# A change to a kernel

A Trainium2 kernel in raw Bass. Each change is traced through the code before it is run; then its result is given, and at the end why.

## The inputs

From the reference program:

~~~python
kernel_name = 'mk_decoder_postln_d1_seqx_r4_3fc7e9'
~~~

The reference program's inputs, by name, type and shape:

~~~text
x: float32 [2, 1024, 256]
ctx_1024: float32 [2, 77, 256]
mask_BxS2_bf1: bool [2, 77]
L0_attn_w_qkv: float32 [256, 768]
L0_attn_w_out: float32 [256, 256]
L0_attn_bandha_gate: float32 [16, 8]
L0_xattn_Wq: float32 [256, 256]
L0_xattn_bq: float32 [256]
L0_xattn_Wk: float32 [256, 256]
L0_xattn_bk: float32 [256]
L0_xattn_Wv: float32 [256, 256]
L0_xattn_bv: float32 [256]
L0_xattn_Wo: float32 [256, 256]
L0_xattn_bo: float32 [256]
L0_ffn_router_w: float32 [256, 16]
L0_ffn_expert_bias: float32 [16]
L0_ffn_shared_w1: float32 [1, 256, 1024]
L0_ffn_shared_w2: float32 [1, 256, 1024]
L0_ffn_shared_w3: float32 [1, 1024, 256]
L0_ffn_routed_w1: float32 [16, 256, 256]
L0_ffn_routed_w2: float32 [16, 256, 256]
L0_ffn_routed_w3: float32 [16, 256, 256]
~~~

## The kernel

This version passes the check below. Parts that the changes do not touch are left out, as marked.

~~~python
from contextlib import ExitStack
import numpy as np
import concourse.bass as bass
from concourse import mybir
ALU = mybir.AluOpType
ACT = mybir.ActivationFunctionType
AX = mybir.AxisListType
F32 = mybir.dt.float32
BF16 = mybir.dt.bfloat16
I32 = mybir.dt.int32
U32 = mybir.dt.uint32
U16 = mybir.dt.uint16
U8 = mybir.dt.uint8
P = 128
B, S, D = 2, 1024, 256
TOK = B * S
HD = 16
SKV = 77
KD = D // P
CH = 512
NCH = TOK // CH
CPB = S // CH
GH = 4
NG = D // HD // GH
NN = B * NG
QT = S // P
TPC = CH // P
NT = TOK // P
FH = 1024
NE, RH, TOPK = 16, 256, 2
TILES = (TOPK * TOK + NE * (P - 1)) // P
EPS = 1e-5
SCALE = float(HD) ** -0.5
# ... lines 34 to 37 left out
ITEMS = 3
QUERY_PARTS = (0, 0, 0, 1, 1, 2)
KEY_PARTS = (0, 1, 2, 0, 1, 0)
STACK = len(QUERY_PARTS) * HD
# ... lines 42 to 66 left out
class Attention:
    def __init__(self, causal):
        self.causal = causal
        self.keys = P if causal else SKV
        if causal:
            self.units = []
            for i in range(QT):
                for kc in range(i // TPC + 1):
                    w = min(CH, (i + 1) * P - CH * kc)
                    per = CH // w
                    self.units += [(i, kc, h0, per, w) for h0 in range(0, GH, per)]
            order = ((0, 3, 1, 2), (0, 7, 1, 6, 5, 4, 2, 3))
            self.steps = [(c, j, max(0, j - TPC * c) * P) for c in range(CPB) for j in order[c]]
# ... lines 80 to 82 left out
        else:
            self.units = [(i, 0, 0, GH, SKV) for i in range(QT)]
            self.steps = [(c, 0, 0) for c in range(CPB)]
# ... lines 86 to 88 left out
        self.nu, self.ns = len(self.units), len(self.steps)
        self.last = [max(s for s, e in enumerate(self.steps) if e[0] == c) for c in range(CPB)]
        self.diagonal = [s for s, (c, j, _) in enumerate(self.steps) if causal and j >= TPC * c]
        self.top_row = STACK + self.extra
        self.max_rows, self.exp_rows = STACK + self.extra, STACK + self.extra + 3
    def units_of(self, s, quarter):
        if s >= self.unit_steps:
            return range(0)
        at = 4 * s + quarter
        return range(self.nu * at // (4 * self.unit_steps), self.nu * (at + 1) // (4 * self.unit_steps))
    def output_at(self, s, lag):
        return [(back, c) for back in (1, 0) for c in range(CPB) if self.last[c] + lag == s + self.ns * back]
SELF, CROSS = Attention(True), Attention(False)
def decoder_layer(nc, x, xT, ctxT, mask, w_qkv, gate_raw, gate_pick, phase, w_out, w_q, b_q, w_k, b_k, w_v, b_v,
                  w_o, b_o, router_w, expert_bias, sw1, sw2, sw3, rw1, rw2, rw3,
                  ident_f, ident_b, causal, before, out):
    q_parts_d = nc.dram_tensor("q_parts_d", [3, NN, GH * HD, S], BF16, kind="Internal").ap()
    k_parts_d = nc.dram_tensor("k_parts_d", [3, NN, GH * HD, S], BF16, kind="Internal").ap()
    xq_parts_d = nc.dram_tensor("xq_parts_d", [3, NN, GH * HD, S], BF16, kind="Internal").ap()
    xk_parts_d = nc.dram_tensor("xk_parts_d", [3, NN, GH * HD, SKV], BF16, kind="Internal").ap()
    o_self_d = nc.dram_tensor("o_self_d", [NN, P, S], F32, kind="Internal").ap()
    o_cross_d = nc.dram_tensor("o_cross_d", [NN, P, S], F32, kind="Internal").ap()
    slots_x_d = nc.dram_tensor("slots_x_d", [(TILES + 1) * P, D], F32, kind="Internal").ap()
    slots_y_d = nc.dram_tensor("slots_y_d", [TILES * P, D], F32, kind="Internal").ap()
    ctx = ExitStack()
    with ctx:
# ... lines 115 to 120 left out
        PS = ctx.enter_context(nc.psum_tensor("PS", [P, 8, CH], F32))
        feat_a = sb("feat_a", [P, KD, TOK])
        feat_b = sb("feat_b", [P, KD, TOK])
        rows = sb("rows", [P, NT, D])
# ... lines 125 to 129 left out
        def carve(region, key, shape, dt=F32, parts=P):
            words = int(np.prod(shape)) * (2 if dt == BF16 else 4) // 4
            at = used.get(key, 0)
# ... lines 133 to 142 left out
        rows_flat = rows[:].rearrange("p t d -> p (t d)")
        wqkv_s = carve(rows_flat, "rows", [KD, 3 * D])
        gate_rows = carve(rows_flat, "rows", [2, D])
        phase_s = carve(rows_flat, "rows", [S])
        mask_b = carve(rows_flat, "rows", [B * SKV])
        xk_rest = carve(rows_flat, "rows", [KD, B * SKV])
        bv_b = carve(rows_flat, "rows", [D])
# ... lines 150 to 152 left out
        probs = carve(region_r, "r", [4, GH, CH])
# ... lines 154 to 157 left out
        o_blk = carve(region_s, "s", [CPB, CH])
        o_nrm = carve(region_s, "s", [CPB, CH])
        o_rec = carve(region_s, "s", [CPB, CH // 32])
        xk_all = carve(region_s, "s", [NN, GH * SKV], BF16)
        xv_all = carve(region_s, "s", [NN, GH * HD])
        fill_row = carve(region_s, "s", [3, B * SKV], BF16, parts=1)
        v_all = feat_b[:].rearrange("p k t -> p (k t)").rearrange("p (n t r) -> p n t r", n=NN, t=QT)
        whole = carve(region_m, "m", [ITEMS, CH])
        rest = carve(region_m, "m", [ITEMS, CH])
        parts = carve(region_m, "m", [ITEMS, 3, CH], BF16)
# ... lines 168 to 177 left out
        gathered = region_r[:, 0:NT * TOPK * D].rearrange("p (t k d) -> p t k d", t=NT, k=TOPK)
# ... lines 179 to 181 left out
        shared = feat_a[:].rearrange("p k t -> p (k t)").rearrange("p (t d) -> p t d", d=D)
        hidT = carve(region_w, "w2", [4, CH])
        sil = carve(region_m, "m2", [2, CH])
        scores = carve(region_m, "m2", [NT, NE])
        select = carve(region_m, "m2", [NT, NE])
        best = carve(region_m, "m2", [TOPK, 2, NT])
        onehot = carve(region_m, "m2", [TOPK, NE, NT])
        picked = carve(region_m, "m2", [NE, NT])
        work = carve(region_m, "m2", [NE, NT])
        scan_keep = carve(region_m, "m2", [NE, NT])
        rev_e = carve(region_m, "m2", [NE])
        experts = carve(region_m, "m2", [4, NE])
        slots_f = carve(region_m, "m2", [TOPK, NT])
# ... lines 195 to 218 left out
        gates = sb("gates", [P, TOPK, NT])
        slots_u = sb("slots_u", [P, TOPK, NT], U32)
# ... lines 221 to 226 left out
        xT_in, oT_in, oxT_in = sems("xT_in", NCH), sems("oT_in", NCH), sems("oxT_in", NCH)
# ... lines 228 to 230 left out
        ctx_ready, ctx_step, v_ready, v_taken = map(sem, ("ctx_ready", "ctx_step", "v_ready", "v_taken"))
# ... lines 232 to 234 left out
        parts_stored = sems("parts_stored", ITEMS)
        set_up = sem("set_up")
        iota_ready = sem("iota_ready")
        class Signals:
            def __init__(self, a):
# ... lines 240 to 254 left out
                self.o_stored = sems(f"{a}_o_stored", CPB)
        class BlockSignals:
            def __init__(self, a):
                self.out_ready = sem(f"{a}_out_ready")
                self.added = sem(f"{a}_added")
# ... lines 260 to 266 left out
        ss, cs = Signals("self"), Signals("cross")
        n1, n2, n3 = BlockSignals("norm1"), BlockSignals("norm2"), BlockSignals("norm3")
# ... lines 269 to 273 left out
        scattered, gathered_in = sem("scattered"), sems("gathered_in", NCH)
        hid_ready, sil_done, hid_done, acc_ready, acc_taken, down_done = map(sem, (
            "hid_ready", "sil_done", "hid_done", "acc_ready", "acc_taken", "down_done"))
# ... lines 277 to 280 left out
        final_step, out_stored = sem("final_step"), sem("out_stored")
        block = ctx.enter_context(nc.Block())
        LOOPS = (NN - 2) // RING
        N_ITEMS = 4 * NCH
        @block.sync
        def _(sync):
# ... lines 287 to 289 left out
            sync.dma_start(wqkv_s, w_qkv.rearrange("(k p) n -> p k n", p=P)).then_inc(wqkv_in, 16)
            xT_v = xT.rearrange("(k p) t -> p k t", p=P)
            for n in range(NCH):
                sync.dma_start(feat_a[:, :, n * CH:(n + 1) * CH], xT_v[:, :, n * CH:(n + 1) * CH]).then_inc(xT_in[n], 16)
            for dst, src in ((idf[:], ident_f), (idb[:].bitcast(U16), ident_b), (causal_s[:].bitcast(U16), causal), (before_s[:], before)):
                sync.dma_start(dst, src).then_inc(ident_in, 16)
            def store_parts(it, n, m, dst_d, tile):
                sync.wait_ge(part3_ready, it + 1)
                b, c = divmod(n, CPB)
# ... lines 299 to 309 stand in the diff
                    for r0, r1, s0, count, copies in row_groups(order):
                        src = src_d[s0:s0 + count, bass.ds(n, 1)].rearrange("s o (d h) t -> s (o d) (h t)", d=HD)
                        if copies > 1:
                            src = src.to_broadcast([copies, HD, GH * S])
                        dst = st[r0 * HD:r1 * HD, p, :, :].rearrange("r h t -> r (h t)")
                        sync.dma_start(dst, src).then_inc(s.stacks_in[p], 16)
            def store_output(A, s, dst_d, n, c):
                sync.wait_ge(s.o_ready, CPB * (n + 1) + (c + 1))
                sync.sem_inc(sync_turn, 1)
                dst = dst_d[bass.ds(n, 1), :, c * CH:(c + 1) * CH].rearrange("o r t -> (o r) t")
                sync.dma_start(dst, o_nrm[:, c, :]).then_inc(s.o_stored[c], 16)
            def store_top_rows(A, s, n, p):
                sync.wait_ge(s.top_split, 3 * n + 3)
# ... lines 323 to 329 stand in the diff
                    if not last:
                        store_top_rows(A, s, n + 1, (p + 1) % RING)
                    if not A.causal:
                        store_output(A, s, dst_d, n, 0)
# ... lines 334 to 341 stand in the diff
                        n = RING * i + p
# ... lines 343 to 362 stand in the diff
                    g0 = NG * b + 2 * m
                    src = xk_parts[:, :, (B * m + b) * SKV:(B * m + b + 1) * SKV]
                    sync.dma_start(xk_parts_d[:, g0:g0 + 2, :, :].rearrange("s g r t -> (g r) s t"), src).then_inc(xk_stored, 16)
            sync.wait_ge(xk_stored, 16 * KD * B)
            sync.wait_ge(ones_rows, 2)
            for r, part in enumerate(KEY_PARTS):
                src = xk_parts_d[part].rearrange("n (d h) t -> d n (h t)", d=HD)
                sync.dma_start(xk_all[r * HD:(r + 1) * HD, :, :], src).then_inc(xk_in, 16)
            for r in range(3):
                for b in range(B):
                    src = fill_row[:, r, b * SKV:(b + 1) * SKV][:, None, :].to_broadcast([1, NG * GH, SKV])
                    dst = xk_all[STACK + r:STACK + r + 1, NG * b:NG * (b + 1), :].rearrange("o g (h t) -> o (g h) t", h=GH)
                    sync.dma_start(dst, src).then_inc(xk_in, 16)
# ... lines 376 to 387 stand in the diff
                sync.dma_start(dst, src.rearrange("(k p) n -> p k n", p=P)).then_inc(shared_w_in, 16)
            sync.dma_start(sw3_s, sw3.rearrange("(k p) n -> p k n", p=P)).then_inc(shared_w_in, 16)
            for q in range(4):
                e0, e1 = NE // 4 * q, NE // 4 * (q + 1)
                for w, src in enumerate((rw1, rw2)):
                    dst = w12_s[:, e0:e1, :, w * RH:(w + 1) * RH].rearrange("p e k n -> p (e k) n")
                    sync.dma_start(dst, src[e0:e1].rearrange("e (k p) n -> p (e k) n", p=P)).then_inc(routed_w_in[q], 16)
                dst = w3_s[:, e0:e1, :, :].rearrange("p e k n -> p (e k) n")
                sync.dma_start(dst, rw3[e0:e1].rearrange("e (k p) n -> p (e k) n", p=P)).then_inc(routed_w_in[q], 16)
            def load_slot(j, p):
                src = slots_x_d[bass.ds(j * P, P), :]
                sync.dma_start(xs_in[:, p, :], src).then_inc(slot_in[p], 16)
# ... lines 400 to 403 left out
            sync.wait_ge(scattered, 16 * TOPK * NT)
# ... lines 405 to 410 left out
            with sync.Fori(1, (TILES - 1) // 2) as i:
# ... lines 412 to 420 left out
            for n in range(NCH):
                sync.wait_ge(n3.normed, TPC * (n + 1))
                sync.dma_start(out_v[:, TPC * n:TPC * (n + 1), :], rows[:, TPC * n:TPC * (n + 1), :]).then_inc(out_stored, 16)
# ... lines 424 to 427 left out
        def _(pool):
# ... lines 429 to 435 left out
            def part3(it):
                r = it % ITEMS
                pool.wait_ge(part2_ready, it + 1)
                pool.tensor_tensor(parts[:, r, 2, :], rest[:, r, :], parts[:, r, 1, :], ALU.subtract).then_inc(part3_ready, 1)
            for it in range(N_ITEMS):
                part3(it)
            def stage(A, s, n, p):
                if A.causal:
                    src = v_all[:, bass.ds(n, 1), :, :].rearrange("p o t (h d) -> p (o t) h d", d=HD)
                    pool.tensor_copy(v_st[:, p, :, :, 0:HD], src).then_inc(s.staged, 1)
                else:
                    src = xv_all[:, bass.ds(n, 1), :].rearrange("p o (h d) -> p (o h) d", d=HD)
                    pool.tensor_copy(v_st[:, p, 0, :, 0:HD], src).then_inc(s.staged, 1)
                    keys = k_st[:, p, :, :].rearrange("p h t -> p (h t)")[:, 0:GH * SKV]
                    pool.tensor_copy(keys, xk_all[:, bass.ds(n, 1), :].rearrange("p o t -> p (o t)")).then_inc(s.staged, 1)
            def scale_output(s, n, c):
                pool.wait_ge(s.rec_ready, CPB * n + c + 1)
                blocks = o_blk[:, c, :].rearrange("p (q r) -> p q r", r=32)[:, :, 0:HD]
                rec = o_rec[:, c, :, None].to_broadcast([P, CH // 32, HD])
                pool.tensor_tensor(blocks, blocks, rec, ALU.mult).then_inc(s.o_scaled, 1)
            def self_attention(A, s):
# ... lines 457 to 471 left out
                with pool.Fori(0, LOOPS) as i:
# ... lines 473 to 476 left out
            def cross_attention(A, s):
# ... lines 478 to 482 left out
                with pool.Fori(0, LOOPS) as i:
# ... lines 484 to 491 left out
            pool.wait_ge(set_up, 6)
            self_attention(SELF, ss)
            for it in range(N_ITEMS, N_ITEMS + KD * NCH):
                part3(it)
            for n in range(NCH):
                pool.wait_ge(n1.turned_taken, KD * (n + 1))
                pool.wait_ge(small_in, SMALL)
                tiles = rows[:, TPC * n:TPC * (n + 1), :]
                pool.tensor_tensor(tiles, tiles, bo_b[:, None, :].to_broadcast([P, TPC, D]), ALU.add).then_inc(bias_added, 1)
            pool.wait_ge(xk_in, 16 * (len(KEY_PARTS) + 3 * B))
            cross_attention(CROSS, cs)
            pool.wait_ge(slots_ready, 1)
            pool.wait_ge(zeroed, 32)
            for t in range(NT):
                for k in range(TOPK):
                    pool.indirect_dma_start(out=slots_x_d, out_offset=bass.IndirectOffsetOnAxis(ap=slots_u[:, k, t:t + 1], axis=0),
                                            in_=rows[:, t, :], in_offset=None).then_inc(scattered, 16)
# ... lines 509 to 511 left out
            for t in range(NT):
                for k in range(TOPK):
                    pool.indirect_dma_start(out=gathered[:, t, k, :], out_offset=None, in_=slots_y_d,
                                            in_offset=bass.IndirectOffsetOnAxis(ap=slots_u[:, k, t:t + 1], axis=0)
                                            ).then_inc(gathered_in[t // TPC], 16)
        @block.scalar
        def _(act):
# ... lines 519 to 528 left out
            for dst, src in small:
                act.dma_start(dst, src).then_inc(small_in, 16)
            assert 16 * len(small) == SMALL
            act.wait_ge(set_up, 1)
# ... lines 533 to 537 left out
            for k in range(4):
                act.wait_ge(gate_ready, k + 1)
                act.activation(gate[:, k // 2, (k % 2) * CH:(k % 2 + 1) * CH], PS[:, k, :], ACT.Copy).then_inc(gate_out, 1)
            def part1(it):
                act.wait_ge(whole_ready, it + 1)
                if it >= ITEMS:
                    act.wait_ge(parts_stored[it % ITEMS], 16 * (it // ITEMS))
                act.activation(parts[:, it % ITEMS, 0, :], whole[:, it % ITEMS, :], ACT.Copy).then_inc(part1_ready, 1)
            def part2(it):
                act.wait_ge(rest_ready, it + 1)
                act.activation(parts[:, it % ITEMS, 1, :], rest[:, it % ITEMS, :], ACT.Copy).then_inc(part2_ready, 1)
            for n in range(NCH):
                b, c = divmod(n, CPB)
# ... lines 551 to 555 left out
                for v in range(2):
                    act.wait_ge(v_ready, 2 * n + v + 1)
                    for u in range(2):
                        ins = act.activation(v_all[:, NG * b:NG * (b + 1), TPC * c + 2 * v + u, :],
                                             PS[:, 4 + v, u * D:(u + 1) * D].rearrange("p (g r) -> p g r", g=NG), ACT.Copy)
                    ins.then_inc(v_taken, 1)
            act.wait_ge(v_ready, 2 * NCH)
            act.wait_ge(ctx_step, 13)
            act.dma_start(rows[:], x.rearrange("b (t p) d -> p (b t) d", p=P)).then_inc(rows_in, 16)
            def attention(A, s):
                def exponentials(n):
                    for st, (c, j, q0) in enumerate(A.steps):
                        act.wait_ge(s.values_done, A.ns * n + (st + 1))
                        for hp in range(2):
                            act.wait_ge(s.scores_ready, 2 * (A.ns * n + st) + hp + 1)
                            act.activation(probs[0:A.keys, st % A.slots, 2 * hp:2 * hp + 2, q0:CH],
                                           PS[0:A.keys, 2 + 2 * hp:4 + 2 * hp, q0:CH], ACT.Exp, scale=SCALE).then_inc(s.exp_done, 1)
                with act.Fori(0, LOOPS) as i:
                    for p in range(RING):
                        exponentials(RING * i + p)
                exponentials(NN - 2)
                exponentials(NN - 1)
            def norm(g, n):
                act.wait_ge(g.var_ready, n + 1)
                act.wait_ge(g.rstd_ready, n)
                act.activation(std[:], mean_var[:, :, 1], ACT.Sqrt, bias=eps_s[:]).then_inc(g.std_ready, 1)
            def take_turned(g, n):
                for k in range(KD):
                    act.wait_ge(g.turned, KD * n + k + 1)
                    act.activation(feat_b[:, k, n * CH:(n + 1) * CH], PS[:, 4 + k, :], ACT.Copy).then_inc(g.turned_taken, 1)
            attention(SELF, ss)
            for n in range(NCH + 1):
                if n < NCH:
                    norm(n1, n)
                if n:
                    take_turned(n1, n - 1)
                    it = N_ITEMS + KD * (n - 1)
# ... lines 593 to 596 left out
            attention(CROSS, cs)
            for n in range(NCH + 1):
                if n < NCH:
                    norm(n2, n)
                if n:
                    take_turned(n2, n - 1)
            act.wait_ge(logits_ready, 1)
            act.activation(scores, PS[:, 7, 0:NT * NE].rearrange("p (t e) -> p t e", e=NE), ACT.Sigmoid).then_inc(scores_done, 1)
            def shared_chunk(n):
                for h in range(FH // P):
                    act.wait_ge(hid_ready, 2 * (FH // P) * n + 2 * h + 1)
                    act.wait_ge(hid_done, (FH // P) * n + max(0, h - 1))
                    act.activation(sil[:, h % 2, :], PS[:, 2 * (h % 2), :], ACT.Silu).then_inc(sil_done, 1)
            for n in range(NCH // 2):
                shared_chunk(n)
            def slot_turn(j, p):
                act.wait_ge(slot_turned, j + 1)
                act.activation(xs_T[:, p, :], PS[:, p, 0:KD * P], ACT.Copy).then_inc(slot_T, 1)
            def slot_silu(j, p):
                act.wait_ge(slot_hid, j + 1)
                if not (isinstance(j, int) and j < 2):
                    act.wait_ge(slot_h, j - 1)
                act.activation(xs_sil[:, p, :], PS[:, 2 + p, 0:RH], ACT.Silu).then_inc(slot_sil, 1)
            act.wait_ge(acc_taken, 4 * NCH // 2)
            slot_turn(0, 0)
            for j in range(2):
                slot_turn(j + 1, (j + 1) % 2)
                slot_silu(j, j)
            with act.Fori(1, (TILES - 1) // 2) as i:
                for p in range(2):
                    slot_turn(2 * i + p + 1, 1 - p)
                    slot_silu(2 * i + p, p)
            slot_silu(TILES - 1, 0)
            with act.Fori(NCH // 2, NCH) as n:
                shared_chunk(n)
            for n in range(NCH):
                norm(n3, n)
        @block.tensor
        def _(pe):
            pe.wait_ge(gate_prod, 1)
            for k in range(4):
                pe.matmul(PS[:, k, :], gate_rows[:, 0, (k // 2) * P:(k // 2 + 1) * P],
                          phase_s[:, (k % 2) * CH:(k % 2 + 1) * CH], start=True, stop=True).then_inc(gate_ready, 1)
            pe.wait_ge(small_in, SMALL)
            for m in range(KD):
                for k in range(KD):
                    mm = pe.matmul(PS[:, 6, m * B * SKV:(m + 1) * B * SKV], wk_s[:, k, m * P:(m + 1) * P], ctxT_s[:, k, :],
                                   start=(k == 0), stop=(k == KD - 1))
# ... lines 645 to 652 left out
            for n in range(NCH):
                pe.wait_ge(xT_in[n], 16)
                for m in range(4):
                    if n:
                        pe.wait_ge(whole_ready, 4 * (n - 1) + m + 1)
                    for k in range(KD):
                        mm = pe.matmul(PS[:, m, :], wqkv_s[:, k, m * P:(m + 1) * P], feat_a[:, k, n * CH:(n + 1) * CH],
# ... lines 660 to 663 left out
                for v in range(2):
                    for u in range(2):
                        t0 = n * CH + (2 * v + u) * P
                        for k in range(KD):
                            mm = pe.matmul(PS[:, 4 + v, u * D:(u + 1) * D], feat_a[:, k, t0:t0 + P], wqkv_s[:, k, 2 * D:3 * D],
                                           start=(k == 0), stop=(k == KD - 1))
                    mm.then_inc(v_ready, 1)
            def attention(A, s):
# ... lines 672 to 678 left out
                def max_unit(n, p, k):
# ... lines 680 to 682 left out
                    for a in range(nh):
                        keys = (k_st[0:A.max_rows, p, h0 + a, kc * CH:kc * CH + w] if A.causal else
# ... lines 685 to 694 left out
                def scores(n, p, st, hp):
# ... lines 696 to 698 left out
                    for h in (2 * hp, 2 * hp + 1):
                        keys = (k_st[0:A.exp_rows, p, h, j * P:(j + 1) * P] if A.causal else
                                k_st[0:A.exp_rows, p, :, :].rearrange("p h t -> p (h t)")[:, h * SKV:(h + 1) * SKV])
                        mm = pe.matmul(PS[0:A.keys, 2 + h, q0:CH], keys,
                                       q_st[0:A.exp_rows, p, h, c * CH + q0:(c + 1) * CH], start=True, stop=True)
                    mm.then_inc(s.scores_ready, 1)
                def values(n, p, st, hp):
                    c, j, q0 = A.steps[st]
                    if hp == 0:
# ... lines 708 to 710 left out
                        if j == 0:
                            pe.wait_ge(s.staged, staged * (n + 1))
                            pe.wait_ge(s.o_taken, CPB * n + (c + 1))
                    for h in (2 * hp, 2 * hp + 1):
                        mm = pe.matmul(PS[32 * h:32 * h + 32, 6 + c, q0:CH], v_st[0:A.keys, p, j, h, :],
                                       probs[0:A.keys, st % A.slots, h, q0:CH], start=(j == 0), stop=(st == A.last[c]),
# ... lines 717 to 719 left out
                def pair(n, i, q):
# ... lines 721 to 729 left out
                    for st in range(A.ns):
# ... lines 731 to 733 left out
                        for hp in range(2):
                            if st >= A.lag:
                                values(n, p, st - A.lag, hp)
                            elif not first:
# ... lines 738 to 747 left out
                with pe.Fori(0, LOOPS) as i:
# ... lines 749 to 754 left out
            def out_projection(g, n, w, in_sems):
                pe.wait_ge(in_sems[n], 16 * KD)
                for t in range(TPC * n, TPC * (n + 1)):
                    if t >= TPC:
                        pe.wait_ge(g.added, t - TPC + 1)
                    for k in range(KD):
                        mm = pe.matmul(PS[:, t % TPC, 0:D], feat_a[:, k, t * P:(t + 1) * P], w[:, k, :],
                                       start=(k == 0), stop=(k == KD - 1))
                    mm.then_inc(g.out_ready, 1)
            def turn(g, n):
                for k in range(KD):
                    if n:
                        pe.wait_ge(g.turned_taken, KD * (n - 1) + k + 1)
                    for u in range(TPC):
                        t = TPC * n + u
                        pe.wait_ge(g.normed, t + 1)
                        mm = pe.transpose(PS[:, 4 + k, u * P:(u + 1) * P], rows[:, t, k * P:(k + 1) * P], idf[:])
                    mm.then_inc(g.turned, 1)
            pe.wait_ge(whole_ready, N_ITEMS)
# ... lines 774 to 776 left out
            pe.wait_ge(set_up, 6)
            attention(SELF, ss)
            pe.wait_ge(ss.o_taken, CPB * (NN + 1))
            for n in range(NCH + 1):
                if n < NCH:
                    out_projection(n1, n, wo_s, oT_in)
                if n:
                    turn(n1, n - 1)
                    pe.wait_ge(n1.turned_taken, KD * n)
                    for m in range(KD):
                        if n > 1:
                            pe.wait_ge(whole_ready, N_ITEMS + KD * (n - 2) + m + 1)
                        for k in range(KD):
                            mm = pe.matmul(PS[:, 6 + m, :], wq_s[:, k, m * P:(m + 1) * P], feat_b[:, k, (n - 1) * CH:n * CH],
                                           start=(k == 0), stop=(k == KD - 1))
                        mm.then_inc(projected, 1)
            pe.wait_ge(n1.added, NT)
            pe.wait_ge(whole_ready, N_ITEMS + KD * NCH)
            pe.wait_ge(xk_in, 16 * (len(KEY_PARTS) + 3 * B))
            pe.wait_ge(ones_rows, 4)
            attention(CROSS, cs)
            pe.wait_ge(cs.o_taken, CPB * (NN + 1))
            for n in range(NCH + 1):
                if n < NCH:
                    out_projection(n2, n, wxo_s, oxT_in)
# ... lines 802 to 809 left out
            pe.wait_ge(n2.added, NT)
            def count_tokens():
# ... lines 812 to 815 left out
                pe.matmul(PS[:, 7, NE * NT:2 * NE * NT], ones_s[:], flat, start=True, stop=True).then_inc(counts_ready, 1)
            count_tokens()
            def shared_chunk(n):
                hs = FH // P
                for h in range(hs + 1):
                    if h < hs:
                        pe.wait_ge(hid_done, hs * n + max(0, h - 1))
                        for w, ws in enumerate((sw1_s, sw2_s)):
                            for k in range(KD):
                                mm = pe.matmul(PS[:, 2 * (h % 2) + w, :], ws[:, k, h * P:(h + 1) * P],
                                               feat_b[:, k, bass.ds(n * CH, CH)], start=(k == 0), stop=(k == KD - 1))
                            mm.then_inc(hid_ready, 1)
                    if h:
                        pe.wait_ge(hid_done, hs * n + h)
                        if h == 1:
                            pe.wait_ge(acc_taken, TPC * n)
                        for u in range(TPC):
                            mm = pe.matmul(PS[:, 4 + u, 0:D], hidT[:, (h - 1) % 4, u * P:(u + 1) * P], sw3_s[:, h - 1, :],
                                           start=(h == 1), stop=(h == hs))
                        mm.then_inc(down_done, 1)
# ... lines 836 to 839 left out
            pe.wait_ge(acc_taken, TPC * NCH // 2)
# ... lines 841 to 907 left out
        def _(v):
            v.memset(ntop[:], 0.0).then_inc(set_up, 1)
            v.memset(tops[:], LOWEST).then_inc(set_up, 1)
            v.memset(eps_s[:], EPS).then_inc(set_up, 1)
            v.memset(k_st[STACK:STACK + 3], 1.0).then_inc(set_up, 1)
            v.memset(v_st[:], 0.0).then_inc(set_up, 1)
            v.wait_ge(set_up, 5)
            v.memset(v_st[:, :, :, :, HD:HD + 1], 1.0).then_inc(set_up, 1)
# ... lines 916 to 919 left out
            v.tensor_tensor(gate_rows[:, 0, :], gate_rows[:, 0, :], gate_rows[:, 1, :], ALU.mult).then_inc(gate_prod, 1)
# ... lines 921 to 923 left out
            for m in range(KD):
                v.tensor_scalar(xk_whole[:, m, :], PS[:, 6, m * B * SKV:(m + 1) * B * SKV], bk_s[:, m:m + 1], None,
                                ALU.add).then_inc(ctx_step, 1)
            v.wait_ge(ctx_step, 3)
            v.tensor_tensor(xk_whole, xk_whole, mask_b[:, None, :].to_broadcast([P, KD, B * SKV]), ALU.mult).then_inc(ctx_step, 1)
# ... lines 929 to 939 left out
            for b in range(B):
                v.tensor_tensor(xv_all[0:SKV, NG * b:NG * (b + 1), :], PS[0:SKV, 7, b * D:(b + 1) * D].rearrange("p (g r) -> p g r", g=NG),
                                bv_b[0:SKV].rearrange("p (g r) -> p g r", g=NG), ALU.add).then_inc(ctx_step, 1)
            for r in range(3):
                v.tensor_scalar(fill_row[:, r, :], mask_b[0:1], -1.0, FILL_PARTS[r], ALU.add, ALU.mult).then_inc(ctx_step, 1)
            def take_whole(it, make):
                r = it % ITEMS
                v.wait_ge(projected, it + 1)
                if it >= ITEMS:
                    v.wait_ge(part1_ready, it - ITEMS + 1)
                    v.wait_ge(rest_ready, it - ITEMS + 1)
                make(whole[:, r, :]).then_inc(whole_ready, 1)
            def take_rest(it):
                r = it % ITEMS
                v.wait_ge(part1_ready, it + 1)
                if it >= ITEMS:
                    v.wait_ge(part3_ready, it - ITEMS + 1)
# ... lines 957 to 972 left out
            def attention(A, s):
# ... lines 974 to 984 left out
                def split_tops(n):
                    v.wait_ge(s.unit_ready, ring_units * (n + 1))
                    v.wait_ge(s.top_rows_in, 48 * n)
                    src = PS[0:GH * QT, A.nu % 2, 0:P]
                    v.tensor_copy(ntop_p[:, 0, :], src).then_inc(s.top_split, 1)
                    v.wait_ge(s.top_split, 3 * n + 1)
                    v.tensor_tensor(ntop_r, src, ntop_p[:, 0, :], ALU.subtract).then_inc(s.unit_taken, 1)
# ... lines 992 to 995 left out
                def take_output(n, c):
                    v.wait_ge(s.values_done, A.slots + A.ns * n + A.last[c] + 1)
                    v.wait_ge(s.o_ready, CPB * n + (c + 1))
                    v.transpose(o_blk[:, c, :], PS[:, 6 + c, :]).then_inc(s.o_taken, 1)
                    v.wait_ge(s.o_taken, CPB * (n + 1) + c + 1)
                    v.reciprocal(o_rec[:, c, :], o_blk[:, c, HD:CH:32]).then_inc(s.rec_ready, 1)
                def give_output(n, c):
                    v.wait_ge(s.o_scaled, CPB * n + c + 1)
                    v.wait_ge(s.o_stored[c], 16 * (n + 1))
# ... lines 1005 to 1022 left out
                v.sem_inc(s.o_taken, CPB)
                v.sem_inc(s.o_ready, CPB)
# ... lines 1025 to 1029 left out
                with v.Fori(0, LOOPS) as i:
# ... lines 1031 to 1037 left out
            def moments(g, n):
                for u in range(TPC):
                    v.wait_ge(g.added, TPC * n + u + 1)
                    v.bn_stats(stats[:, u, :], rows[:, TPC * n + u, :]).then_inc(g.stat_step, 1)
                for u in range(TPC):
                    v.wait_ge(g.stat_step, 2 * TPC * n + u + 1)
                    v.bn_aggr(mean_var[:, u, :], stats[:, u, :]).then_inc(g.stat_step, 1)
                v.wait_ge(g.stat_step, 2 * TPC * (n + 1))
                v.sem_inc(g.var_ready, 1)
            def add_block(g, n):
                for u in range(TPC):
                    t = TPC * n + u
                    v.wait_ge(g.out_ready, t + 1)
                    v.tensor_tensor(rows[:, t, :], PS[:, u, 0:D], rows[:, t, :], ALU.add).then_inc(g.added, 1)
                moments(g, n)
            def normalise(g, n):
                v.wait_ge(g.std_ready, n + 1)
                v.reciprocal(rstd[:], std[:]).then_inc(g.rstd_ready, 1)
                v.wait_ge(g.rstd_ready, n + 1)
                for u in range(TPC):
                    t = TPC * n + u
                    v.tensor_scalar(rows[:, t, :], rows[:, t, :], mean_var[:, u, 0:1], rstd[:, u:u + 1],
                                    ALU.subtract, ALU.mult).then_inc(g.normed, 1)
            v.wait_ge(set_up, 6)
            v.wait_ge(zeroed, 32)
            attention(SELF, ss)
            v.wait_ge(ss.scores_ready, 2 * SELF.ns * NN)
            v.memset(q_st[STACK:STACK + 3], 1.0).then_inc(ones_rows, 1)
            v.wait_ge(ss.tops_ready, NN)
            v.memset(tops[:], LOWEST).then_inc(ones_rows, 1)
            v.wait_ge(rows_in, 16)
            for n in range(NCH + 1):
                if n < NCH:
                    add_block(n1, n)
                if n:
                    split(N_ITEMS + KD * (n - 1), [biased(m) for m in range(KD)])
                if n < NCH:
                    normalise(n1, n)
            v.wait_ge(ones_rows, 5)
            attention(CROSS, cs)
            for n in range(NCH):
                v.wait_ge(bias_added, n + 1)
                add_block(n2, n)
                normalise(n2, n)
# ... lines 1082 to 1091 left out
            v.tensor_scalar(rev_e, iota_e[:], -1.0, float(NE), ALU.mult, ALU.add).then_inc(route_step, 1)
            v.wait_ge(scores_done, 1)
            v.tensor_tensor(select, scores, ebias_b[:, None, :].to_broadcast([P, NT, NE]), ALU.add).then_inc(route_step, 1)
            steps += 5
            for k in range(TOPK):
# ... lines 1097 to 1100 left out
                v.tensor_tensor(by_token(work), select, best[:, k, 0, :, None].to_broadcast([P, NT, NE]),
# ... lines 1102 to 1104 left out
                v.tensor_tensor(by_token(work), by_token(work), rev_e[:, None, :].to_broadcast([P, NT, NE]),
                                ALU.mult).then_inc(route_step, 1)
# ... lines 1107 to 1111 left out
                v.tensor_tensor(by_token(onehot[:, k]), rev_e[:, None, :].to_broadcast([P, NT, NE]),
                                best[:, k, 1, :, None].to_broadcast([P, NT, NE]), ALU.is_equal).then_inc(route_step, 1)
                steps += 1
                if k == 0:
                    routed()
                    v.scalar_tensor_tensor(select, by_token(onehot[:, k]), LOWEST, select, ALU.mult, ALU.add).then_inc(route_step, 1)
                    steps += 1
            routed()
            v.tensor_tensor(picked, onehot[:, 0], onehot[:, 1], ALU.add).then_inc(counted, 1)
            for k in range(TOPK):
                v.tensor_tensor(by_token(work), by_token(onehot[:, k]), scores, ALU.mult).then_inc(route_step, 1)
                steps += 1
                routed()
                v.tensor_reduce(gates[:, k, :], by_token(work), AX.X, ALU.add).then_inc(route_step, 1)
# ... lines 1126 to 1128 left out
            before_n = PS[:, 7, 0:NE * NT].rearrange("p (e t) -> p e t", e=NE)
            in_tile = PS[:, 7, NE * NT:2 * NE * NT].rearrange("p (e t) -> p e t", e=NE)
            v.tensor_tensor_scan(work.rearrange("p e t -> p (e t)"), scan_keep.rearrange("p e t -> p (e t)"),
                                 PS[:, 7, NE * NT:2 * NE * NT], 0.0, ALU.mult, ALU.add).then_inc(route_step, 1)
            steps += 1
            routed()
            v.tensor_scalar(tiles_i[:], work[:, :, NT - 1], float(P - 1), None, ALU.add).then_inc(route_step, 1)
# ... lines 1136 to 1143 left out
            v.tensor_tensor_scan(experts[:, 1, :], experts[:, 3, :], experts[:, 0, :], 0.0, ALU.mult, ALU.add).then_inc(route_step, 1)
# ... lines 1145 to 1150 left out
            v.tensor_tensor(work, work, before_n, ALU.add).then_inc(route_step, 1)
# ... lines 1152 to 1154 left out
            v.scalar_tensor_tensor(work, experts[:, 2, :, None].to_broadcast([P, NE, NT]), float(P), work,
                                   ALU.mult, ALU.add).then_inc(route_step, 1)
            steps += 1
            for k in range(TOPK):
                routed()
                v.tensor_tensor(picked, onehot[:, k], work, ALU.mult).then_inc(route_step, 1)
                steps += 1
                routed()
                v.tensor_reduce(slots_f[:, k, :], by_token(picked), AX.X, ALU.add).then_inc(route_step, 1)
                steps += 1
            routed()
            v.tensor_copy(slots_u[:], slots_f).then_inc(slots_ready, 1)
            ended = xs_out[0:1].rearrange("p r n -> p (r n)")[:, 0:48 * NE].rearrange("p (j e) -> p j e", e=NE)
            v.tensor_tensor(ended, iota_t[:, :, None].to_broadcast([1, 48, NE]),
                            experts[0:1, 1, None, :].to_broadcast([1, 48, NE]), ALU.is_ge).then_inc(route_step, 1)
            steps += 1
            routed()
            v.tensor_reduce(tile_work, ended, AX.X, ALU.add).then_inc(route_step, 1)
            steps += 1
            routed()
            v.tensor_scalar(expert_of[:], tile_work, float(NE - 1), None, ALU.min).then_inc(expert_ready, 1)
            def shared_chunk(n):
                hs = FH // P
                for h in range(hs):
                    v.wait_ge(hid_ready, 2 * hs * n + 2 * h + 2)
                    v.wait_ge(sil_done, hs * n + h + 1)
                    v.wait_ge(down_done, hs * n + max(0, h - 3))
                    v.tensor_tensor(hidT[:, h % 4, :], sil[:, h % 2, :], PS[:, 2 * (h % 2) + 1, :], ALU.mult).then_inc(hid_done, 1)
                v.wait_ge(down_done, hs * (n + 1))
                v.sem_inc(vector_turn, 1)
                for u in range(TPC):
                    dst = shared[:, bass.ds(TPC * n + u, 1), :].rearrange("p o d -> p (o d)")
                    v.tensor_copy(dst, PS[:, 4 + u, 0:D]).then_inc(acc_taken, 1)
            for n in range(NCH // 2):
                shared_chunk(n)
            def multiply(i, p):
                j = 2 * i + p
                v.wait_ge(slot_sil, j + 1)
                if not (isinstance(j, int) and j < 2):
                    v.wait_ge(slot_hturned, j - 1)
                v.tensor_tensor(xs_h[:, p, :], xs_sil[:, p, :], PS[:, 2 + p, RH:2 * RH], ALU.mult).then_inc(slot_h, 1)
# ... lines 1196 to 1210 left out
            step(1, 1)
            with v.Fori(2, (TILES - 1) // 2) as i:
                for p in range(2):
                    step(i, p)
            i = (TILES - 1) // 2
            multiply(i, 0)
            take_slot(i - 1, 0)
            take_hidden(i - 1, 1)
# ... lines 1219 to 1241 stand in the diff
def _gate_rows(values):
    raw = np.zeros((P, D), values.dtype)
    pick = np.zeros((P, D), np.float32)
    row = 0
    for c, cycle in enumerate(TALA_CYCLES):
        for r in range(cycle):
            for h in range(c, _HEADS, len(TALA_CYCLES)):
                raw[row, HD * h:HD * (h + 1)] = values[h, r]
                pick[row, HD * h:HD * (h + 1)] = 1
# ... lines 1251 to 1253 left out
def _phase_rows():
    rows = np.zeros((P, S), np.float32)
    row = 0
    for cycle in TALA_CYCLES:
        for r in range(cycle):
            rows[row, r::cycle] = 1
            row += 1
    return rows
def _operands(inputs):
    g = {k: np.asarray(v) for k, v in inputs.items()}
# ... lines 1264 to 1283 left out
    return {k: np.ascontiguousarray(v) for k, v in ops.items()}
def kernel(**inputs):
# ... lines 1286 to 1290 left out
    for name, a in _operands(inputs).items():
# ... lines 1292 to 1297 left out
~~~

## The check

Each version is built for the chip and then run in the instruction-level simulator with its race detector on. The run must end, and the outputs must be finite and agree with the reference within bounds. A version can fail by a data race, a semaphore race, a deadlock, NaN or inf, wrong values, a read of memory that it has not written, or a refusal by the build. The simulator fills memory that was never written with NaN and refuses most reads of bytes that still belong to an earlier tile.

## Change 1, to the kernel above

~~~diff
--- before.py
+++ after.py
@@ -299,11 +299,9 @@
                 g0 = NG * b + 2 * tile
                 dst = dst_d[:, g0:g0 + 2, :, c * CH:(c + 1) * CH].rearrange("s g r t -> (g r) s t")
                 sync.dma_start(dst, parts[:, it % ITEMS, :, :]).then_inc(parts_stored[it % ITEMS], 16)
-            for n in range(NCH):
-                for m in range(4):
-                    store_parts(4 * n + m, n, m, (q_parts_d, k_parts_d)[m // KD], m % KD)
-            for r in range(ITEMS):
-                sync.wait_ge(parts_stored[r], 16 * len(range(r, N_ITEMS, ITEMS)))
+            def wait_stored(items):
+                for r in range(ITEMS):
+                    sync.wait_ge(parts_stored[r], 16 * len(range(r, items, ITEMS)))
             def load_stacks(A, s, n, p):
                 for st, order, src_d in ((q_st, QUERY_PARTS, q_parts_d if A.causal else xq_parts_d),
                                          (k_st, KEY_PARTS, k_parts_d))[0:2 if A.causal else 1]:
@@ -323,7 +321,13 @@
                 for k in range(3):
                     dst = q_st[A.top_row + k:A.top_row + k + 1, p, :, :].rearrange("o h (i t) -> o (h i) t", t=P)
                     sync.dma_start(dst, ntop_p[:, k:k + 1, :]).then_inc(s.top_rows_in, 16)
-            def attention(A, s, dst_d):
+            def load_output(in_sems, src_d, n):
+                b, c = divmod(n, CPB)
+                for k in range(KD):
+                    g0 = NG * b + 2 * k
+                    src = src_d[g0:g0 + 2, :, c * CH:(c + 1) * CH].rearrange("g (h r) t -> (g h) r t", r=32)[:, 0:HD, :]
+                    sync.dma_start(feat_a[:, k, n * CH:(n + 1) * CH], src).then_inc(in_sems[n], 16)
+            def attention(A, s, dst_d, in_sems):
                 def pair(n, p, last):
                     if A.causal:
                         store_output(A, s, dst_d, n, 0)
@@ -334,8 +338,6 @@
                     store_output(A, s, dst_d, n, 1)
                 for c in range(CPB):
                     sync.sem_inc(s.o_stored[c], 16)
-                load_stacks(A, s, 0, 0)
-                load_stacks(A, s, 1, 1)
                 store_top_rows(A, s, 0, 0)
                 with sync.Fori(0, LOOPS) as i:
                     for p in range(RING):
@@ -343,20 +345,25 @@
                         sync.wait_ge(s.values_done, A.slots + A.ns * n)
                         load_stacks(A, s, n + 2, (p + 2) % RING)
                         pair(n, p, False)
+                for c in range(CPB):
+                    sync.wait_ge(s.o_stored[c], 16 * (NG + 1))
+                    load_output(in_sems, dst_d, c)
                 pair(NN - 2, (NN - 2) % RING, False)
                 pair(NN - 1, (NN - 1) % RING, True)
                 for c in range(CPB):
                     sync.wait_ge(s.o_stored[c], 16 * (NN + 1))
-            def load_output(dst_sems, src_d):
-                for n in range(NCH):
-                    b, c = divmod(n, CPB)
-                    for k in range(KD):
-                        g0 = NG * b + 2 * k
-                        src = src_d[g0:g0 + 2, :, c * CH:(c + 1) * CH].rearrange("g (h r) t -> (g h) r t", r=32)[:, 0:HD, :]
-                        sync.dma_start(feat_a[:, k, n * CH:(n + 1) * CH], src).then_inc(dst_sems[n], 16)
-            sync.wait_ge(set_up, 6)
-            attention(SELF, ss, o_self_d)
-            load_output(oT_in, o_self_d)
+                    load_output(in_sems, dst_d, CPB + c)
+            for n in range(NCH):
+                for m in range(4):
+                    store_parts(4 * n + m, n, m, (q_parts_d, k_parts_d)[m // KD], m % KD)
+                if n == CPB - 1:
+                    wait_stored(4 * CPB)
+                    sync.wait_ge(set_up, 6)
+                    load_stacks(SELF, ss, 0, 0)
+                    load_stacks(SELF, ss, 1, 1)
+            wait_stored(N_ITEMS)
+            sync.wait_ge(v_ready, 2 * NCH)
+            attention(SELF, ss, o_self_d, oT_in)
             sync.wait_ge(ctx_step, 13)
             for m in range(KD):
                 for b in range(B):
@@ -376,12 +383,14 @@
             for n in range(NCH):
                 for m in range(KD):
                     store_parts(N_ITEMS + KD * n + m, n, m, xq_parts_d, m)
-            total = N_ITEMS + KD * NCH
-            for r in range(ITEMS):
-                sync.wait_ge(parts_stored[r], 16 * len(range(r, total, ITEMS)))
+                if n == CPB - 1:
+                    wait_stored(N_ITEMS + KD * CPB)
+                    load_stacks(CROSS, cs, 0, 0)
+                    load_stacks(CROSS, cs, 1, 1)
+            wait_stored(N_ITEMS + KD * NCH)
             sync.wait_ge(ones_rows, 4)
-            attention(CROSS, cs, o_cross_d)
-            load_output(oxT_in, o_cross_d)
+            sync.wait_ge(n1.out_ready, NT)
+            attention(CROSS, cs, o_cross_d, oxT_in)
             sync.wait_ge(cs.values_done, CROSS.slots + CROSS.ns * NN)
             sync.wait_ge(bias_added, NT // TPC)
             for dst, src in ((sw1_s, sw1), (sw2_s, sw2)):
@@ -1219,23 +1228,23 @@
             take_slot(i - 1, 1)
             take_hidden(i, 0)
             take_slot(i, 0)
-            with v.Fori(NCH // 2, NCH) as n:
-                shared_chunk(n)
-            final = 0
-            for n in range(NCH):
+            def finish(n):
                 tiles = rows[:, TPC * n:TPC * (n + 1), :]
                 v.wait_ge(acc_taken, TPC * (n + 1))
                 v.tensor_tensor(tiles, tiles, shared[:, TPC * n:TPC * (n + 1), :], ALU.add).then_inc(final_step, 1)
-                final += 1
                 v.wait_ge(gathered_in[n], 16 * TOPK * TPC)
                 for k in range(TOPK):
-                    v.wait_ge(final_step, final)
+                    v.wait_ge(final_step, (TPC + 1) * n + 1 + TPC * k)
                     for t in range(TPC * n, TPC * (n + 1)):
                         v.scalar_tensor_tensor(rows[:, t, :], gathered[:, t, k, :], gates[:, k, t:t + 1], rows[:, t, :],
                                                ALU.mult, ALU.add).then_inc(final_step if k == 0 else n3.added, 1)
-                    final += TPC if k == 0 else 0
                 moments(n3, n)
                 normalise(n3, n)
+            for n in range(NCH // 2, NCH):
+                shared_chunk(n)
+                finish(n - NCH // 2)
+            for n in range(NCH // 2, NCH):
+                finish(n)
 _HEADS = D // HD
 def _columns():
     return np.array([GH * HD * g + HD * h + d for g in range(NG) for d in range(HD) for h in range(GH)])
~~~

### Trace

1. Hunks in order.
 - Sync, projection: the store loop moves later; `wait_stored(items)` replaces the wait on `parts_stored`.
 - Sync, `load_output`: now takes one chunk n and moves above `attention`, which gains `in_sems`.
 - Sync, `attention`: loses `load_stacks(…0,0)` and `(…1,1)`; after the Fori it waits `o_stored[c]` at `16 * (NG + 1)` and loads batch 0 into `feat_a`; batch 1 follows at the end.
 - Sync, first use: stores interleaved with the two self `load_stacks` at n = 1; new wait on `v_ready`.
 - Sync, cross: the same hoist for `q_st`, plus a wait on `n1.out_ready`.
 - Vector, tail: `finish(n)` replaces the final loop and is interleaved with `shared_chunk` for n = 2, 3. Touches `rows`, `shared`, `gathered`, `acc_taken`, `final_step`, and n3's semaphores.

2. Constants: B=2, NCH=4, CPB=2, NG=4, NN=8, NT=16, KD=2, TPC=4, N_ITEMS=16, FH//P=8.

3. Do the early self stacks read stored data? At n = 1, items 0..7 have been issued. `wait_stored(8)` asks for 48, 48, 32 (items 0,3,6; 1,4,7; 2,5). No later item has been issued, so only those eight DMAs can supply the counts, and each is complete. Items 0..7 have b = 0 and both values of c, which cover groups 0..3; the loads read groups 0 and 1. Rows 0..95 of `q_st` and `k_st` are written, while the memset of `k_st[STACK:STACK + 3]` is on rows 96..98 and `set_up` 6 is awaited anyway. Whether `q_st` shares bytes with another buffer lies in omitted lines.

4. Can that wait stall a producer? `set_up` reaches 6 from Vector's opening memsets, and `parts_stored` depends only on DMAs already issued. No cycle arises.

5. Can `o_stored[c] >= 80` be met by a later store's partial increments? The Trainium skill's DMA page warns of exactly this for two DMAs in flight on one semaphore. `store_output(n)` waits `o_ready` at `CPB * (n + 1) + (c + 1)`, and Vector's `give_output(n, c)` first waits `o_stored[c]` at `16 * (n + 1)`. For n = 4 that is 80: the initial 16 plus the stores of n = 0..3. Thus store 4 is issued only after store 3 has landed, and one store per c is in flight. The chain closes this question.

6. Who still uses `feat_a` when batch 0 is loaded? In self attention the xT readers are the q/k and v matmuls; `sync.wait_ge(v_ready, 2 * NCH)` is 8, reached by the last v matmul, and the Trainium skill says MATMULs complete in program order. In cross attention the reader is `out_projection(n1, …)`, and `n1.out_ready` at 16 covers its last tile. `oT_in[n]` still receives 32 from two DMAs, as `16 * KD` requires.

7. Cross stacks: `wait_stored(20)` asks for 112, 112, 96, matching items 0..19 already issued. Overwriting `q_st` slots 0 and 1 needs self attention's matmuls finished; items 16..19 derive from `projected` matmuls that PE issues after `attention(SELF, ss)`. Rows 96 and above are not touched. Ordered.

8. Vector tail, counts. `finish(0)` makes 1 + 4 increments of `final_step`; the waits are 5n + 1 for k = 0 and 5n + 5 for k = 1. For n = 3 they are 16 and 20, matching totals 15 + 1 and 15 + 5. `acc_taken` at 4(n + 1) is already met when each `finish` starts. Counts hold.

9. Does the new Vector order agree with Scalar's order? Vector now runs `shared_chunk(2)`, `finish(0)`, `shared_chunk(3)`, `finish(1)`, `finish(2)`, `finish(3)`. `finish(0)` ends with `normalise(n3, 0)`, whose first line is `v.wait_ge(g.std_ready, n + 1)`, that is n3.std_ready >= 1. The printed increment is in Scalar's `norm`: `act.activation(std[:], …, ACT.Sqrt, bias=eps_s[:]).then_inc(g.std_ready, 1)`.

10. Scalar's tail is outside the diff: `with act.Fori(NCH // 2, NCH) as n: shared_chunk(n)` and only then `for n in range(NCH): norm(n3, n)`. Scalar must therefore finish chunk 3 before `norm(n3, 0)`.

11. Can Scalar finish chunk 3 while Vector sits in `finish(0)`? After chunk 2, `hid_done` is 8 * 3 = 24. For n = 3:
 - h = 0: `hid_ready` 49, `hid_done` 24: passes once PE has run, since no print shows PE otherwise held.
 - h = 1: `hid_done` 24 + max(0, 0) = 24, passes.
 - h = 2: `hid_done` 24 + 1 = 25. The 25th increment is Vector's `v.tensor_tensor(hidT[…], sil[…], …).then_inc(hid_done, 1)` for h = 0 of `shared_chunk(3)`, which stands behind `finish(0)`.
 PE likewise stops: at h = 1 of chunk 3 it issues its hidden matmuls, then needs `hid_done` at 25.

12. Could anything else raise n3.std_ready or hid_done? `n3` is its own `BlockSignals`, and `norm` waits `rstd_ready` at n, so it carries no preset; the only printed increments of `hid_done` are in Vector's `shared_chunk`. Vector's queue is in order, so chunk 3 cannot pass the blocked wait. The cycle is Vector `normalise(n3, 0)` → Scalar `norm(n3, 0)` → Scalar `shared_chunk(3)` at h = 2 → Vector `shared_chunk(3)`, behind `normalise(n3, 0)`. The old order ran chunk 3 on Vector before the first n3 normalisation, and so had no such cycle.

13. Weighing: the sync hoists are covered by printed waits, with buffer aliasing in omitted lines the only loose end. The tail cycle does not depend on timing: `finish(0)` cannot get past `std_ready`, whether or not the omitted pool waits also hold `gathered_in[0]`. The forecast is a hang in the final phase, with Vector, Scalar and PE waiting on each other.

Verdict before the run: it deadlocks (chance of passing: 3 in 100).

### Result

The version deadlocked.

~~~text
DeadlockException: Deadlock detected!
simulate(): machine quiescent with 10 timeline(s) still parked — deadlock:
  Core 0: ACT waits for PE, PE waits for DVE, DVE waits for ACT.
  The program has branches, so an instruction said to be still to come may never run.
  Core 0: ACT is stuck at I-2406 (RegisterAlu, just before kernel.py:618): hid_ready (Sem229) is 52 and must be >= 53. PE I-5855 (Matmult, kernel.py:834) adds 1 on each pass of its loop, and PE is stuck in that loop at I-5867; 15 more instructions would add to it.
  Core 0: PE is stuck at I-5867 (RegisterAlu, just before kernel.py:842): hid_done (Sem231) is 24 and must be >= 25. DVE I-7955 (TensorTensor, kernel.py:1191) would add 1, but comes 6 instructions after I-7946, where DVE is stuck; 7 more instructions would add to it.
  Core 0: DVE is stuck at I-7946 (Reciprocal, kernel.py:1064): norm3_std_ready (Sem207) is 0 and must be >= 1. ACT I-2448 (Activation, kernel.py:590) would add 1, but comes 21 instructions after I-2406, where ACT is stuck; 3 more instructions would add to it.
  Core 0: PL is stuck at I-8118 (EventSemaphore, just after kernel.py:523): barrier
~~~

## Trying a fix

Step 12 of the trace names this cycle: ACT lacks hid_ready 53 (it is 52), PE lacks hid_done 25 (24), DVE lacks norm3_std_ready 1 (0). Scalar's tail must follow Vector's new order, one norm after each chunk; reordering Vector would undo the change.

~~~diff
--- before.py
+++ after.py
@@ -637,7 +637,8 @@
                     slot_silu(2 * i + p, p)
             slot_silu(TILES - 1, 0)
-            with act.Fori(NCH // 2, NCH) as n:
+            for n in range(NCH // 2, NCH):
                 shared_chunk(n)
-            for n in range(NCH):
+                norm(n3, n - NCH // 2)
+            for n in range(NCH // 2, NCH):
                 norm(n3, n)
         @block.tensor
~~~

Scalar now runs chunk 2, norm 0, chunk 3, norms 1 to 3, as Vector does, so std_ready 1 arrives before either engine needs chunk 3. The norms keep their sequence and counts, and norm 0 waits only on Vector's var_ready after chunk 2. Pool already stands at the barrier, so the gathers are not held. What remains is a race or an overlap of buffers in left-out lines that the deadlock hid. Chance of passing: 88 in 100.

The patched version passed the check.

The run confirms the reordered Scalar tail; the patched version was not run on a chip. It cures the fault. It gives up the Silus of chunk 3 at h = 0 and 1 overlapping `finish(0)` up to the end of its `moments`, and Scalar's `Fori` there. "Reordering Vector would undo the change" says too much: it would undo only the Vector tail and leave the sync hoists. "Step 12 of the trace names this cycle" is not exact: step 12 leads from Scalar straight to Vector, while the message leads through PE. No run tested the sync hoists alone.

## Why change 1 failed

The rule comes from the code, and the message confirms it: two in-order engines that meet on a semaphore must reach it in compatible program order. In the first kernel both of Vector's last chunks preceded every n3 normalisation, which matched Scalar's tail.

A chip run would be harmed too, though not run: the waits are the kernel's own, and the Trainium skill's page on debugging hangs lists unsatisfiable semaphore waits among their causes.

The trace in hindsight. The forecast was right. Steps 9 to 11 decided it.

One edge in step 12 is not the wait at which Scalar stops: "Scalar `shared_chunk(3)` at h = 2 → Vector `shared_chunk(3)`". Scalar tests `hid_ready` at 2 * 8 * 3 + 4 + 1 = 53 before `hid_done` at 25, so it waits on PE, and PE waits on Vector. Step 11 lists only `hid_done` for h = 2 and omits that 53. Its PE stop at `hid_done` 25 is exact.

Step 5 rests on the left-out end of `give_output`, where `o_ready` is presumably raised. The patched version leaves the sync hoists as they were and passed, so the check found no fault in them together. That includes the buffer aliasing that step 13 left open.

To carry over. When work on one engine is interleaved between loop trips and contains a wait on another engine, check that the other engine's matching increment does not stand after a later trip that itself needs the first engine, directly or through a third.
